# A change to a kernel

A Trainium2 kernel in raw Bass. Each change is traced through the code before it is run; then its result is given, and at the end why.

## The inputs

From the reference program:

~~~python
kernel_name = 'mk_seq_postln_d1_jaxref_r8_57fcf7'
~~~

The reference program's inputs, by name, type and shape:

~~~text
L0_attn_x: float32 [8, 1024, 128]
L0_attn_W_up: float32 [128, 512]
L0_attn_conv_w: float32 [4, 256]
L0_attn_conv_b: float32 [256]
L0_attn_Wq: float32 [64, 4, 4]
L0_attn_Wk: float32 [64, 4, 4]
L0_attn_Wv: float32 [64, 4, 4]
L0_attn_W_ig: float32 [768, 4]
L0_attn_b_ig: float32 [4]
L0_attn_W_fg: float32 [768, 4]
L0_attn_b_fg: float32 [4]
L0_attn_norm_w: float32 [256]
L0_attn_skip: float32 [256]
L0_attn_W_down: float32 [256, 128]
L0_ffn_gate_w: float32 [16, 128]
L0_ffn_ws_in: float32 [128, 128]
L0_ffn_vs_in: float32 [128, 128]
L0_ffn_ws_out: float32 [128, 128]
L0_ffn_e_win: float32 [16, 128, 64]
L0_ffn_e_vin: float32 [16, 128, 64]
L0_ffn_e_wout: float32 [16, 64, 128]
~~~

## The kernel

This version passes the check below. Parts that the changes do not touch are left out, as marked.

~~~python
from contextlib import ExitStack
import concourse.bass as bass
from concourse import mybir
F32 = mybir.dt.float32
F32R = mybir.dt.float32r
BF16 = mybir.dt.bfloat16
ALU = mybir.AluOpType
ACT = mybir.ActivationFunctionType
AX = mybir.AxisListType
P = 128
EPS_MIX = 1e-6
EPS_LN = 1e-5
NEG = -1e30
def mixer_moe_block(nc, x, W_up, conv_w, conv_b, Wq, Wk, Wv, W_ig, b_ig, W_fg, b_fg, norm_w, skip,
                    W_down, gate_w, ws_in, vs_in, ws_out, e_win, e_vin, e_wout, out):
    B, S, E = x.shape
    INNER = W_up.shape[1] // 2
    NH = b_ig.shape[0]
    DH = INNER // NH
    DV = DH + 1
    TAPS = conv_w.shape[0]
    HALO = TAPS - 1
    NP = INNER // P
    NX, _, HX = e_win.shape
    NJ = NX * HX // P
    TOPK = 4
    G = 512
    NC = G // P
    HALVES = S // G
    NG = B * HALVES
    CS = S // P
    R = B * NH
# ... lines 33 to 37 left out
    xt_d = nc.dram_tensor("xt_scratch", [NG, P, G], F32).ap()
    max_d = nc.dram_tensor("max_scratch", [NG, NH, G], F32).ap()
    inter_d = nc.dram_tensor("inter_scratch", [NG, NH, G], F32).ap()
    decay_d = nc.dram_tensor("decay_scratch", [NH, B, CS], F32).ap()
    with ExitStack() as ctx:
        def sb(name, shape, dt=F32):
            return ctx.enter_context(nc.sbuf_tensor(name, shape, dt))
        def sem(name):
            return ctx.enter_context(nc.semaphore(name))
# ... lines 47 to 50 left out
        bank = [ctx.enter_context(nc.psum_tensor(f"bank{i}", [P, 512], F32)) for i in range(8)]
        ident = sb("ident", [P, P])
# ... lines 53 to 66 left out
        out_hi = sb("out_hi", [P, NJ + 1, E], F32R)
        out_lo = sb("out_lo", [P, NJ + 1, E], F32R)
# ... lines 69 to 90 left out
        waited = sem("waited")
        block = ctx.enter_context(nc.Block())
# ... lines 93 to 98 stand in the diff
        w_up = sb1("w_up", [P, 2 * INNER])
        qkv_block = sb1("qkv_block", [P, 3, NP, P])
        rows = sb1("rows", [8, INNER])
        v_center = sb1("v_center", [P, NP, P])
        w_up_t = sb1("w_up_t", [P, NP, P])
        up_hi = sb1("up_hi", [P, 2 * INNER], F32R)
# ... lines 105 to 122 left out
        rows_a = sb("rows_a", [P, HALVES, P])
        own_max = sb("own_max", [P, HALVES, P])
        run_max = sb("run_max", [P, HALVES, P])
# ... lines 126 to 130 left out
        rows_w = sb("rows_w", [P, HALVES, P])
        rows_floor = sb("rows_floor", [P, HALVES, P])
        rows_inter = sb("rows_inter", [P, HALVES, P])
# ... lines 134 to 144 left out
        xact_stored = sems("xact_stored", HALVES)
        xt_stored = sems("xt_stored", HALVES)
        gate_x_mm = sems("gate_x_mm", HALVES)
        gate_mm = sems("gate_mm", HALVES)
        ends_mm, carry_mm = sem("ends_mm"), sem("carry_mm")
        act_scan = sem("act_scan")
# ... lines 151 to 173 stand in the diff
        nrm = sb("nrm", [P, NC, NH])
        nrm1 = sb("nrm1", [P, NC, NH])
        nrm2 = sb("nrm2", [P, NC, NH])
        var_h = sb("var_h", [P, NC, NH])
        r_h = sb("r_h", [P, NC, NH])
        half = sb("half", [P, NC * NH])
# ... lines 180 to 186 left out
        Y = sb("Y", [P, NC, E])
        yT = sb("yT", [P, G])
        yT_hi = sb("yT_hi", [P, G], F32R)
        yT_lo = sb("yT_lo", [P, G], F32R)
# ... lines 191 to 198 left out
        comb = sb("comb", [P, NC, NX])
        comb2 = sb("comb2", [P, NC, 2 * NX], F32R)
# ... lines 201 to 210 stand in the diff
        ve2 = sb("ve2", [P, NC])
        rs2 = sb("rs2", [P, NC])
        out_sb = sb("out_sb", [P, NC, E])
        xa_in, xT_in, x_res_in = sem("xa_in"), sem("xT_in"), sem("x_res_in")
        z_in = sem("z_in")
        max_in = sem("max_in")
        inter_in = sem("inter_in")
        out_stored = sem("out_stored")
        phase2_const = sem("phase2_const")
        arg_sub = sem("arg_sub")
# ... lines 221 to 238 left out
        Y_done = sem("Y_done")
        yT_mm, yT_out = sem("yT_mm"), sem("yT_out")
        yT_hi_done, yT_lo_done = sem("yT_hi_done"), sem("yT_lo_done")
        logit_mm, ge_done = sem("logit_mm"), sem("ge_done")
# ... lines 243 to 245 left out
        silu_done, h1_done = sem("silu_done"), sem("h1_done")
        bc_mm, h2_done = sem("bc_mm"), sem("h2_done")
# ... lines 248 to 253 stand in the diff
        def nth(g, per, i):
            return g * per + i + 1
        def alone(eng):
# ... lines 257 to 272 stand in the diff
            def load(dst, src, s):
                n[0] += 1
                sp.dma_start(dst, src).then_inc(s, 16)
# ... lines 276 to 299 left out
            def phase1(b):
                first, last = isinstance(b, int) and b == 0, isinstance(b, int) and b == B - 1
                for f in range(HALVES):
                    if not last:
                        sp.wait_ge(xt_mm[f], b + 1)
                        sp.dma_start(x_in[:, f], x_g[HALVES * b + HALVES + f]).then_inc(x_loaded[f], 16)
                    if isinstance(b, int) and HALVES * b + f < FFN_DMAS:
                        load(*ffn_loads[HALVES * b + f], ffn_w_in)
                    sp.wait_ge(xt_out[f], b + 1)
                    sp.dma_start(xt_d[HALVES * b + f], x_t[:, f]).then_inc(xt_stored[f], 16)
                    if f == 1:
                        store_xact(b, 0)
                    elif not first:
# ... lines 313 to 315 left out
                phase1(b)
            with sp.Fori(FFN_DMAS // HALVES, B - 1) as b:
# ... lines 318 to 323 stand in the diff
                for par in range(2):
                    sp.dma_start(inter_w[par * DH:(par + 1) * DH],
                                 inter_d[g].rearrange("(p two) t -> two p t", two=2)[par].partition_broadcast(DH)
# ... lines 327 to 368 stand in the diff
                    load_inter(g + 1)
# ... lines 370 to 387 stand in the diff
            pool.memset(ident[:], 0.0).then_inc(pool_const, 1)
            pool.memset(block_mask[:], 1.0).then_inc(pool_const, 1)
            pool.memset(center[:], -1.0 / DH).then_inc(pool_const, 1)
# ... lines 391 to 399 left out
            pool.affine_select(out=center[:, 0:DH], in_=center[:, 0:DH], compare_op=ALU.is_ge, fill=0.0,
                               base=DH - 1, pattern=[[0, DH]], channel_multiplier=-1).then_inc(pool_const, 1)
            pool.affine_select(out=center[:, DH:P], in_=center[:, DH:P], compare_op=ALU.is_ge, fill=0.0,
                               base=-DH, pattern=[[0, DH]], channel_multiplier=1).then_inc(pool_const, 1)
# ... lines 404 to 424 left out
            pool.tensor_copy(out_hi[:], out_w[:]).then_inc(in_split, 1)
            for m in range(2):
                pool.wait_ge(in_split, 1 + m)
# ... lines 428 to 437 stand in the diff
                if kp == par == 0:
                    pool.wait_ge(max_in, 16 * (g + 1))
                a_g = a_tok[:].rearrange("p b f k h -> p (b f) k h")[:, bass.ds(g, 1)].rearrange("p g k h -> p (g k) h")
                prev(pool, C_done[kp][par], g)
                pool.tensor_tensor(
# ... lines 443 to 446 left out
                    ALU.subtract).then_inc(arg_sub, 1)
            def arg_mask(g, kp, par):
                pool.wait_ge(arg_sub, nth(g, 4, 2 * kp + par))
# ... lines 450 to 453 left out
            def args(g, kp):
                for par in range(2):
                    arg_differences(g, kp, par)
                for par in range(2):
                    arg_mask(g, kp, par)
            def hidden_low(f, j):
# ... lines 460 to 470 stand in the diff
            def weigh_queries(g):
                pool.wait_ge(xa_in, 16 * (g + 1))
                pool.wait_ge(inter_in, 32 * (g + 1))
                prev(pool, u_mm[NC - 1], g)
                pool.tensor_tensor(qs[:], xa[:], inter_w[:], ALU.mult).then_inc(qs_done, 1)
            def mix(g, f):
                dec = decay[:].rearrange("p s (g k) -> p g k s", k=NC)[:, bass.ds(g, 1)].rearrange("p g k s -> p (g k) s")
                more = not (isinstance(g, int) and g == NG - 1)
                def keep_state(k):
# ... lines 480 to 483 left out
                    pool.tensor_tensor(kept[:], state[:], dec[:, k, :].unsqueeze(2).to_broadcast([P, NP, 2 * DV]),
                                       ALU.mult).then_inc(kept_done[k], 1)
                def normalised(kp):
                    c = slice(2 * kp, 2 * kp + 2)
                    pool.wait_ge(nrm_done[3], nth(g, 2, kp))
                    pool.tensor_tensor(r_h[:, c].rearrange("p k h -> p (k h)"), var_h[:, c].rearrange("p k h -> p (k h)"),
                                       half[:, 0:2 * NH], ALU.pow).then_inc(rh_done, 1)
                    pool.wait_ge(rh_done, nth(g, 2, kp))
                    pool.tensor_tensor(hn[:, c].rearrange("p k (h d) -> p (k h) d", d=DH),
                                       u_sb[:, c].rearrange("p k h d -> p (k h) d")[:, :, 0:DH],
                                       r_h[:, c].rearrange("p k h -> p (k h)").unsqueeze(2).to_broadcast([P, 2 * NH, DH]),
                                       ALU.mult).then_inc(hn_done, 1)
# ... lines 496 to 502 left out
                hidden_low(f, 1)
                if more:
                    arg_mask(g + 1, 0, 0)
# ... lines 506 to 518 stand in the diff
                    arg_mask(g + 1, 1, 1)
                for j in range(6, NJ + 1):
# ... lines 521 to 528 stand in the diff
                pool.wait_ge(ve2_done, f + 1)
                power(rs2[:], ve2[:], rs2_done)
# ... lines 531 to 546 stand in the diff
        @block.scalar
        def _(act):
            def copy(dst, src):
                return act.activation(dst, src, ACT.Copy)
            def phase1_xact(b, f):
                if not (isinstance(b, int) and b == 0):
                    act.wait_ge(xact_stored[f], 16 * b)
                    act.wait_ge(gate_mm[f], b)
# ... lines 555 to 612 left out
            def mix_front(g):
                for p in range(NP):
                    act.wait_ge(key_mm[p], g + 1)
                    prev(act, keytok_mm[1], g)
                    copy(keyT[:, p], bank[1 + p][:]).then_inc(key_out[p], 1)
                act.wait_ge(val_mm[0], g + 1)
                copy(vals[:, 0:2, :, 0:DH].rearrange("p k h d -> p (k h) d"),
                     bank[3][:].rearrange("p (q d) -> p q d", d=DH)).then_inc(val_out[0], 1)
            def decays(g, first=0, last=4):
                for q in range(first, last):
                    act.wait_ge(arg_masked, nth(g, 4, q))
                    d = D[:, q // 2, q % 2].rearrange("p k s t -> p (k s t)")
                    act.activation(d, d, ACT.Exp).then_inc(D_done, 1)
            def mix(g, f):
                if f is not None:
                    ffn_head(f)
                for j in range(NJ + 1):
                    if f is not None:
                        ffn_slot(f, j)
                    if j == 1:
                        act.wait_ge(xa_in, 16 * (g + 1))
                        prev(act, down_mm, g)
# ... lines 635 to 640 stand in the diff
                        if k == 0:
                            prev(act, hn_done, g, 2)
                        copy(u_sb[:, k].rearrange("p h d -> p (h d)"), bank[3][:, 0:NH * DV]).then_inc(u_out[k], 1)
                        if k % 2:
                            c = slice(k - 1, k + 1)
                            act.wait_ge(u_out[k], g + 1)
                            if k == 1:
                                prev(act, ssq_done, g, 2)
                            else:
                                act.wait_ge(ssq_done, nth(g, 2, 0))
                            act.activation(sq[:].rearrange("p k h d -> p (k h) d"),
                                           u_sb[:, c].rearrange("p k h d -> p (k h) d")[:, :, 0:DH],
                                           ACT.Square).then_inc(sq_done, 1)
                last = isinstance(g, int) and g == NG - 1
                if not last:
                    decays(g + 1, 0, 2)
                if f is not None:
# ... lines 658 to 672 stand in the diff
            def hidden_high(f, j):
                if j:
# ... lines 675 to 687 stand in the diff
                copy(oT[:], bank[7][:]).then_inc(oT_done, 1)
            def ffn_slot(f, j):
                if j == 2:
                    act.wait_ge(combT_mm, f + 1)
                    prev(act, bc_mm, f, NJ)
                    copy(combT[0:2 * NX], bank[6][0:2 * NX, :]).then_inc(combT_out, 1)
                if j:
                    hidden_high(f, j - 1) if j != 2 else None
                act.wait_ge(hin_mm, nth(f, NJ + 1, j))
                if j >= 2:
                    act.wait_ge(h1_done, nth(f, NJ + 1, j - 2))
                act.activation(s_in[:, j % 2], bank[4][:], ACT.Silu).then_inc(silu_done, 1)
                if j == 2:
                    hidden_high(f, 1)
            def ffn(f):
# ... lines 703 to 708 stand in the diff
            phase1(0)
            with act.Fori(1, B - 1) as b:
                phase1(b)
            phase1(B - 1)
            phase1_xact(B - 1, 1)
            act.preload_act_table_set("natural_log_exp_and_others")
            for f in range(HALVES):
                act.wait_ge(gate_mm[f], B)
            act.activation(abs_f[:].rearrange("p f t -> p (f t)"), bank[5][:, HALVES * P:], ACT.Abs,
                           bias=b_f[:]).then_inc(act_scan, 1)
            act.wait_ge(act_scan, 1)
            act.activation(exp_f[:], abs_f[:], ACT.Exp, scale=-1.0).then_inc(act_scan, 1)
            act.wait_ge(act_scan, 2)
# ... lines 722 to 734 stand in the diff
            act.wait_ge(dve_scan, DVE_SCAN)
            act.activation(rows_floor[:], rows_floor[:], ACT.Exp, scale=-1.0).then_inc(act_scan, 1)
            decays(0)
            groups(act, mix, ffn)
        @block.vector
        def _(dve):
# ... lines 741 to 743 left out
            dve.tensor_tensor(up_lo[:], w_up[:], up_hi[:].bitcast(F32), ALU.subtract).then_inc(up_split, 1)
# ... lines 745 to 818 left out
            i.then_inc(dve_scan, 1)
            dve.wait_ge(dve_scan, SCAN_MAX)
            last_max = run_max[:, :, P - 1]
            dve.tensor_scalar(neg_end[:], last_max, -1.0, None, ALU.mult).then_inc(dve_scan, 1)
            dve.tensor_tensor(flat_rows(rows_floor), flat_rows(lfc), flat_rows(run_max), ALU.add).then_inc(dve_scan, 1)
            def back(i, dst):
                dve.wait_ge(back_mm, i + 1)
                d = dst[:].rearrange("p b f k h -> p f k b h")
                s = bank[4 + i][:, 0:CS * R].rearrange("p (f k b h) -> p f k b h", f=HALVES, k=NC, b=B)
                for f in range(HALVES):
                    if dst is floor_tok:
                        j = dve.tensor_scalar(d[:, f], s[:, f], EPS_MIX, None, ALU.add)
                    else:
# ... lines 832 to 840 stand in the diff
            def val_evac(g):
                dve.wait_ge(val_mm[1], g + 1)
                dve.tensor_copy(vals[:, 2:4, :, 0:DH].rearrange("p k h d -> p (k h) d"),
                                bank[0][:].rearrange("p (q d) -> p q d", d=DH)).then_inc(val_out[1], 1)
            def weigh_scores(g, kp):
                for par in range(2):
                    dve.wait_ge(D_done, nth(g, 4, 2 * kp + par))
                    dve.wait_ge(score_mm[kp][par], g + 1)
                    if kp:
                        dve.wait_ge(u_mm[1], g + 1)
                    dve.tensor_tensor(C[:, par].rearrange("p k s t -> p (k s t)"), bank[1 + par][:],
                                      D[:, kp, par].rearrange("p k s t -> p (k s t)"), ALU.mult
                                      ).then_inc(C_done[kp][par], 1)
# ... lines 854 to 896 left out
            flat = lambda t: t[:].rearrange("p k e -> p (k e)")
            def statistics(g, src, st, mv, ve, st_s, mv_s, ve_s):
# ... lines 899 to 907 left out
                dve.tensor_scalar(ve[:], mv[:, :, 1], EPS_LN, None, ALU.add).then_inc(ve_s, 1)
# ... lines 909 to 912 left out
            def mixer_out(g):
                dve.wait_ge(down_mm, g + 1)
                dve.wait_ge(x_res_in, 16 * (g + 1))
                dve.tensor_tensor(flat(y1), bank[3][:], flat(x_res), ALU.add).then_inc(y1_done, 1)
                dve.wait_ge(y1_done, g + 1)
# ... lines 918 to 923 stand in the diff
                weigh_scores(g, 0)
            def mix(g, f):
                weigh_keys(g, 0)
                if f is not None:
                    routing(f, 0)
# ... lines 929 to 934 stand in the diff
                                routing(f, arg)
                        else:
# ... lines 937 to 953 stand in the diff
                if part == 0:
                    dve.wait_ge(ge_done, f + 1)
                    dve.tensor_scalar(ge1[:], ge[:], 1.0, None, ALU.add).then_inc(route, 1)
# ... lines 957 to 987 left out
            def hidden(f, j):
                dve.wait_ge(silu_done, nth(f, NJ + 1, j))
                dve.wait_ge(vin_mm, nth(f, NJ + 1, j))
                if j >= 3:
                    dve.wait_ge(h2_done, nth(f, NJ, j - 3))
                if j == 0:
                    prev(dve, h_lo_done, f, NJ + 1)
                    dst = h2[:, 0]
                else:
                    dst = h1[:, j % 2]
                dve.tensor_tensor(dst, s_in[:, j % 2], bank[5][:], ALU.mult).then_inc(h1_done, 1)
# ... lines 999 to 1009 stand in the diff
                if j >= 2:
                    weigh_hidden(f, j - 1)
                if j <= NJ and j != 2:
# ... lines 1013 to 1020 stand in the diff
                prev(dve, out_stored, f, 16)
                normalise(out_sb, z2, mv2, rs2, out_done)
            def ffn(f):
                routing(f, 0)
                for j in range(NJ + 2):
                    ffn_slot(f, j)
                    if j == 0:
# ... lines 1028 to 1035 stand in the diff
            groups(dve, mix, ffn)
        @block.tensor
        def _(pe):
# ... lines 1039 to 1135 left out
            def mix_front(g):
                mix_keys(g)
                mix_values(g)
            def mix_keys(g):
                pe.wait_ge(xa_in, 16 * (g + 1))
                for p in range(NP):
                    prev(pe, mixed_done[p], g)
                    pe.matmul(bank[1 + p][:], w_key[:, p], xa[:, p], start=True, stop=True).then_inc(key_mm[p], 1)
# ... lines 1144 to 1209 left out
            def down(g, half):
# ... lines 1211 to 1217 left out
                                      start=(p == 0), stop=(p == NP - 1))
                if half:
# ... lines 1220 to 1231 stand in the diff
            def ffn_in(f, j):
                for m, (done, free) in enumerate(((hin_mm, silu_done), (vin_mm, h1_done))):
                    if m and j >= 3:
                        combine_rows(f, j - 1)
                    if j:
# ... lines 1237 to 1243 stand in the diff
                    if j == 0 and m == 0:
                        pe.wait_ge(yT_lo_done, f + 1)
                    pe.matmul(o, in_hi[:, m, j], yT_lo[:], start=False, stop=True).then_inc(done, 1)
# ... lines 1247 to 1252 stand in the diff
            def combine_rows(f, j):
                if j > 1:
                    pe.wait_ge(h2_done, nth(f, NJ, j - 2))
                else:
                    pe.wait_ge(combT_out, f + 1)
                pe.matmul(bank[6][:], pair_rows[:, j - 1], combT[:], start=True, stop=True).then_inc(bc_mm, 1)
# ... lines 1259 to 1276 stand in the diff
                    combine_transposes(f)
                if j <= NJ:
                    ffn_in(f, j)
                if j == 2 or j == NJ + 1:
# ... lines 1281 to 1287 stand in the diff
                    ffn_head(f)
# ... lines 1289 to 1297 stand in the diff
                last = isinstance(g, int) and g == NG - 1
# ... lines 1299 to 1319 stand in the diff
            for k in range(NC):
# ... lines 1321 to 1333 stand in the diff
            groups(pe, mix, ffn)
PE_SLOT = {0: (("C", 0),), 1: (("C", 1), ("S", 1), ("K", 1)), 2: (("C", 2),), 3: (("C", 3),),
           6: (("H", None),), 8: (("D", 0),), 9: (("D", 1),)}
DVE_SLOT = {0: (("route", 1), ("S", 0), ("route", 2)), 1: (("S", 1), ("route", 3), ("C", 1), ("K", 1)), 2: (("S", 2), ("R", 0)),
            3: (("S", 3),), 4: (("R", 1),), 6: (("H", None),)}
U_SLOT = {0: 0, 1: 1, 2: 2, 3: 3}
IDENT = 7
CONSTS = 12
# ... lines 1342 to 1350 stand in the diff
        'L0_ffn_e_vin', 'L0_ffn_e_wout']
_OUTS = [((8, 1024, 128), 'float32')]
def kernel(**inputs):
# ... lines 1354 to 1358 left out
    arrays, args = {}, []
    for name in _INS:
        a = _np.ascontiguousarray(inputs[name])
        arrays[f"in_{name}_dram"] = a
        args.append(nc.dram_tensor(f"in_{name}_dram", a.shape, _mybir.dt.from_np(a.dtype), kind="ExternalInput").ap())
    for i, (shape, dtype) in enumerate(_OUTS):
        dt = _mybir.dt.from_np(_np.dtype(dtype))
        args.append(nc.dram_tensor(f"out_{i}_dram", shape, dt, kind="ExternalOutput").ap())
# ... lines 1367 to 1369 left out
~~~

## The check

Each version is built for the chip and then run in the instruction-level simulator with its race detector on. The run must end, and the outputs must be finite and agree with the reference within bounds. A version can fail by a data race, a semaphore race, a deadlock, NaN or inf, wrong values, a read of memory that it has not written, or a refusal by the build. The simulator fills memory that was never written with NaN and refuses most reads of bytes that still belong to an earlier tile.

## Change 1, to the kernel above

~~~diff
--- before.py
+++ after.py
@@ -93,6 +93,19 @@
         VEC_DMAS = 5
         MIXER_DMAS = 9
         FFN_DMAS = 6
+        xa = sb("xa", [P, NP, G])
+        silu_z = sb("silu_z", [P, NP, G])
+        xT2 = sb("xT2", [P, G])
+        keyT = sb("keyT", [P, NP, G])
+        vals = sb("vals", [P, NC, NH, DV])
+        max_b = sb("max_b", [P, NH, G])
+        D = sb("D", [P, 2, 2, 2, NP, P])
+        C = sb("C", [P, 2, 2, NP, P])
+        inter_w = sb("inter_w", [P, NP, G])
+        keys = sb("keys", [P, 2, INNER])
+        qs = sb("qs", [P, NP, G])
+        state = sb("state", [P, NP, 2 * DV])
+        kept = sb("kept", [P, NP, 2 * DV])
         p1 = ExitStack()
         def sb1(name, shape, dt=F32):
             return p1.enter_context(nc.sbuf_tensor(name, shape, dt))
@@ -151,23 +164,11 @@
         dve_scan = sem("dve_scan")
         back_mm = sem("back_mm")
         back_out = sem("back_out")
+        max_mm, inter_mm = sem("max_mm"), sem("inter_mm")
         max_stored = sem("max_stored")
         rows_stored = sem("rows_stored")
         decay_in = sem("decay_in")
-        xa = sb("xa", [P, NP, G])
-        silu_z = sb("silu_z", [P, NP, G])
-        xT2 = sb("xT2", [P, G])
-        keyT = sb("keyT", [P, NP, G])
-        vals = sb("vals", [P, NC, NH, DV])
-        max_b = sb("max_b", [P, NH, G])
-        D = sb("D", [P, 2, 2, 2, NP, P])
-        C = sb("C", [P, 2, 2, NP, P])
-        inter_w = sb("inter_w", [P, NP, G])
         x_res = sb("x_res", [P, NC, E])
-        keys = sb("keys", [P, 2, INNER])
-        qs = sb("qs", [P, NP, G])
-        state = sb("state", [P, NP, 2 * DV])
-        kept = sb("kept", [P, NP, 2 * DV])
         u_sb = sb("u_sb", [P, NC, NH, DV])
         sq = sb("sq", [P, 2, NH, DH])
         ssq = sb("ssq", [P, NC, NH])
@@ -201,10 +202,11 @@
         combT = sb("combT", [P, G], F32R)
         s_in = sb("s_in", [P, 2, G])
         h1 = sb("h1", [P, 2, G])
-        h2 = sb("h2", [P, 3, G])
-        h_hi = sb("h_hi", [P, 3, G], F32R)
-        h_lo = sb("h_lo", [P, 3, G], F32R)
+        h2 = sb("h2", [P, RB, G])
+        h_hi = sb("h_hi", [P, RB, G], F32R)
+        h_lo = sb("h_lo", [P, RB, G], F32R)
         oT = sb("oT", [P, G])
+        y_res = sb("y_res", [P, NC, E])
         z2 = sb("z2", [P, NC, E])
         st2 = sb("st2", [P, NC, 6])
         mv2 = sb("mv2", [P, NC, 2])
@@ -248,6 +250,7 @@
         h_hi_done, h_lo_done = sem("h_hi_done"), sem("h_lo_done")
         out_hi_mm, out_lo_mm = sem("out_hi_mm"), sem("out_lo_mm")
         oT_done, o_mm = sem("oT_done"), sem("o_mm")
+        y_kept = sem("y_kept")
         z2_done, st2_done, mv2_done, ve2_done = sem("z2_done"), sem("st2_done"), sem("mv2_done"), sem("ve2_done")
         rs2_done = sem("rs2_done")
         out_done = sem("out_done")
@@ -257,16 +260,20 @@
             eng.sem_inc(waited, 1)
         def groups(eng, mix, ffn):
             mix(0, None)
-            with eng.Fori(1, NG - 1) as g:
+            mix(1, 0)
+            with eng.Fori(2, NG - 2) as g:
                 mix(g, g - 1)
+            mix(NG - 2, NG - 3)
             mix(NG - 1, NG - 2)
             ffn(NG - 1)
+        def before(f):
+            return None if isinstance(f, int) and f == 0 else f - 1
+        def is_last(g, n=1):
+            return isinstance(g, int) and g >= NG - n
         def prev(eng, s, g, per=1):
             if isinstance(g, int) and g == 0:
                 return
             eng.wait_ge(s, g * per)
-        def prev2(eng, s, f):
-            eng.wait_ge(s, f + 1)
         @block.sync
         def _(sp):
             n = [0]
@@ -318,6 +325,8 @@
                 phase1(b)
             phase1(B - 1)
             store_xact(B - 1, 1)
+            sp.wait_ge(xt_stored[0], 16 * B)
+            sp.dma_start(xT2[:], xt_d[0]).then_inc(xT_in, 16)
             def load_max(g):
                 sp.dma_start(max_b[:], max_d[g].rearrange("h t -> (h t)").partition_broadcast(P)).then_inc(max_in, 16)
             def load_inter(g):
@@ -327,42 +336,37 @@
                                  ).then_inc(inter_in, 16)
             def load_xa(g):
                 sp.dma_start(xa[:], xact_d[g].rearrange("p (s t) -> p s t", t=G)[:, 0:NP]).then_inc(xa_in, 16)
+            sp.wait_ge(xact_stored[0], 16 * B)
+            load_xa(0)
             def load_z(g):
                 sp.dma_start(silu_z[:], xact_d[g].rearrange("p (s t) -> p s t", t=G)[:, NP:]).then_inc(z_in, 16)
-            for f in range(HALVES):
-                sp.wait_ge(xact_stored[f], 16 * B)
-                sp.wait_ge(xt_stored[f], 16 * B)
-                sp.wait_ge(gate_mm[f], B)
-            sp.dma_start(xT2[:], xt_d[0]).then_inc(xT_in, 16)
-            load_xa(0)
             def store_rows(dram, rows, s, f):
                 by_chunk = dram.rearrange("(b f) h (k t) -> f k b h t", f=HALVES, k=NC)
                 for k in range(NC):
                     sp.dma_start(by_chunk[f, k], rows[k * R:(k + 1) * R, f]).then_inc(s, 16)
-            sp.wait_ge(dve_scan, SCAN_MAX)
-            store_rows(max_d, run_max, max_stored, 0)
-            sp.wait_ge(max_stored, 16 * NC)
-            load_max(0)
-            sp.wait_ge(act_scan, SCAN_INTER)
-            store_rows(inter_d, rows_inter, rows_stored, 0)
+            load_z(0)
+            sp.wait_ge(act_scan, SCAN_DECAY_EXP)
             sp.dma_start(decay_d.rearrange("h b c -> b h c"), rows_decay[:]).then_inc(rows_stored, 16)
-            sp.wait_ge(rows_stored, 16 * (NC + 1))
-            load_inter(0)
+            sp.wait_ge(rows_stored, 16)
             for par in range(2):
                 for p in range(NP):
                     sp.dma_start(decay[par * DH:(par + 1) * DH, p, :],
                                  decay_d[2 * p + par].rearrange("b c -> (b c)").partition_broadcast(DH)
                                  ).then_inc(decay_in, 16)
-            load_z(0)
+            sp.wait_ge(dve_scan, SCAN_MAX)
+            sp.wait_ge(act_scan, SCAN_INTER)
+            for f in reversed(range(HALVES)):
+                store_rows(max_d, run_max, max_stored, f)
+                store_rows(inter_d, rows_inter, rows_stored, f)
+            for f in range(HALVES):
+                sp.wait_ge(xact_stored[f], 16 * B)
+                sp.wait_ge(xt_stored[f], 16 * B)
+                sp.wait_ge(gate_mm[f], B)
             sp.dma_start(x_res[:], x_g[0]).then_inc(x_res_in, 16)
-            store_rows(max_d, run_max, max_stored, 1)
-            store_rows(inter_d, rows_inter, rows_stored, 1)
             sp.wait_ge(max_stored, 16 * HALVES * NC)
             sp.wait_ge(rows_stored, 16 * (HALVES * NC + 1))
             def mix(g, f):
-                sp.wait_ge(arg_sub, nth(g, 4, 3))
-                if not (isinstance(g, int) and g == NG - 1):
-                    load_max(g + 1)
+                if not is_last(g):
                     sp.wait_ge(val_mm[1], g + 1)
                     sp.dma_start(xT2[:], xt_d[g + 1]).then_inc(xT_in, 16)
                     sp.wait_ge(qs_done, g + 1)
@@ -370,18 +374,26 @@
                     sp.wait_ge(skip_done, nth(g, NP, NP - 1))
                     sp.wait_ge(score_mm[1][1], g + 1)
                     load_xa(g + 1)
+                if f is not None and before(f) is not None:
+                    store(before(f))
+                if not is_last(g, 2):
+                    sp.wait_ge(arg_sub, nth(g + 1, 4, 3))
+                    load_max(g + 2)
+                if not is_last(g):
                     for p in range(NP):
                         sp.wait_ge(hs_done[p], g + 1)
                     load_z(g + 1)
-                if f is not None:
-                    store(f)
-                if not (isinstance(g, int) and g == NG - 1):
                     sp.wait_ge(y1_done, g + 1)
                     sp.dma_start(x_res[:], x_g[g + 1]).then_inc(x_res_in, 16)
             def store(f):
                 sp.wait_ge(out_done, f + 1)
                 sp.dma_start(out_g[f], out_sb[:]).then_inc(out_stored, 16)
-            groups(sp, mix, store)
+            sp.wait_ge(arg_sub, 4)
+            load_max(1)
+            def ffn(f):
+                store(f - 1)
+                store(f)
+            groups(sp, mix, ffn)
             sp.wait_ge(out_stored, 16 * NG)
         @block.gpsimd
         def _(pool):
@@ -428,10 +440,6 @@
                 pool.tensor_tensor(in_lo[:, m], in_w[:, m], in_hi[:, m].bitcast(F32), ALU.subtract).then_inc(in_split, 1)
             pool.wait_ge(in_split, 3)
             pool.tensor_tensor(out_lo[:], out_w[:], out_hi[:].bitcast(F32), ALU.subtract).then_inc(in_split, 1)
-            for f in range(HALVES):
-                pool.wait_ge(xact_stored[f], 16 * B)
-                pool.wait_ge(xt_stored[f], 16 * B)
-                pool.wait_ge(gate_mm[f], B)
             pool.memset(vals[:, :, :, DH:DV], 1.0).then_inc(phase2_const, 1)
             masked = pool.to_reg(NEG)
             def arg_differences(g, kp, par):
@@ -460,11 +468,11 @@
                 if f is None:
                     return
                 pool.wait_ge(h_hi_done, nth(f, NJ + 1, j))
-                if j >= 3:
-                    pool.wait_ge(out_lo_mm, nth(f, NJ + 1, j - 3))
+                if j >= RB:
+                    pool.wait_ge(out_lo_mm, nth(f, NJ + 1, j - RB))
                 else:
                     prev(pool, out_lo_mm, f, NJ + 1)
-                pool.tensor_tensor(h_lo[:, j % 3], h2[:, j % 3], h_hi[:, j % 3].bitcast(F32), ALU.subtract
+                pool.tensor_tensor(h_lo[:, j % RB], h2[:, j % RB], h_hi[:, j % RB].bitcast(F32), ALU.subtract
                                    ).then_inc(h_lo_done, 1)
             def power(dst, src, s):
                 pool.tensor_tensor(dst, src, half[:, 0:NC], ALU.pow).then_inc(s, 1)
@@ -506,13 +514,15 @@
                     arg_mask(g + 1, 0, 1)
                 keep_state(3)
                 hidden_low(f, 2)
+                normalised(0)
+                hidden_low(f, 3)
+                normalised(1)
+                if f is not None and before(f) is not None:
+                    norm_power(before(f))
+                hidden_low(f, 4)
                 if more:
                     arg_differences(g + 1, 1, 0)
                     arg_differences(g + 1, 1, 1)
-                hidden_low(f, 3)
-                normalised(0)
-                hidden_low(f, 4)
-                normalised(1)
                 hidden_low(f, 5)
                 if more:
                     arg_mask(g + 1, 1, 0)
@@ -521,8 +531,6 @@
                     hidden_low(f, j)
                 pool.wait_ge(ve1_done, g + 1)
                 power(rs1[:], ve1[:], rs1_done)
-                if f is not None:
-                    norm_power(f)
                 if more:
                     weigh_queries(g + 1)
             def norm_power(f):
@@ -531,16 +539,21 @@
             def ffn(f):
                 for j in range(NJ + 1):
                     hidden_low(f, j)
+                    if j == 3:
+                        norm_power(f - 1)
                 norm_power(f)
             pool.wait_ge(back_out, 1)
             args(0, 0)
+            weigh_queries(0)
+            args(0, 1)
             pool.wait_ge(back_out, BACK)
-            pool.memset(state[:], 0.0).then_inc(phase2_const, 1)
+            for f in range(HALVES):
+                pool.wait_ge(xact_stored[f], 16 * B)
+                pool.wait_ge(xt_stored[f], 16 * B)
+                pool.wait_ge(gate_mm[f], B)
             pool.memset(gext[:, :, NX:NX + TOPK], -1.0).then_inc(phase2_const, 1)
             pool.memset(half[:], -0.5).then_inc(phase2_const, 1)
             pool.memset(combT[:].bitcast(F32), 0.0).then_inc(phase2_const, 1)
-            weigh_queries(0)
-            args(0, 1)
             pool.wait_ge(decay_in, 16 * 2 * NP)
             pool.wait_ge(phase2_const, 5)
             groups(pool, mix, ffn)
@@ -635,6 +648,8 @@
                         for p in range(NP):
                             act.activation(mixed[:, p], xa[:, p], ACT.Copy, scale=vecs[:, p, VS:VS + 1]
                                            ).then_inc(skip_done, 1)
+                    if j == 5 and f is not None:
+                        keep_y(f)
                     if j in U_SLOT:
                         k = U_SLOT[j]
                         act.wait_ge(u_mm[k], g + 1)
@@ -658,15 +673,14 @@
                     hidden_high(f, NJ)
                 if not last:
                     decays(g + 1, 2, 4)
-                if f is not None:
-                    out_copy(f)
                 if not last:
                     mix_front(g + 1)
             def ffn_head(f):
                 act.wait_ge(yT_mm, f + 1)
-                prev2(act, z2_done, f)
-                copy(yT[:], bank[7][:]).then_inc(yT_out, 1)
-                copy(yT_hi[:], bank[7][:]).then_inc(yT_hi_done, 1)
+                copy(yT[:], bank[5][:]).then_inc(yT_out, 1)
+                copy(yT_hi[:], bank[5][:]).then_inc(yT_hi_done, 1)
+                if before(f) is not None:
+                    out_copy(before(f))
                 act.wait_ge(logit_mm, f + 1)
                 act.activation(ge[:].rearrange("p k e -> p (k e)"), bank[6][:, 0:NC * NX], ACT.Exp,
                                scale=-1.0).then_inc(ge_done, 1)
@@ -675,13 +689,17 @@
                     act.wait_ge(h2_done, nth(f, NJ, j - 1))
                 else:
                     act.wait_ge(h1_done, nth(f, NJ + 1, 0))
-                if j >= 3:
-                    act.wait_ge(out_hi_mm, nth(f, NJ + 1, j - 3))
-                    act.wait_ge(h_lo_done, nth(f, NJ + 1, j - 3))
+                if j >= RB:
+                    act.wait_ge(out_hi_mm, nth(f, NJ + 1, j - RB))
+                    act.wait_ge(h_lo_done, nth(f, NJ + 1, j - RB))
                 else:
                     prev(act, out_hi_mm, f, NJ + 1)
                     prev(act, h_lo_done, f, NJ + 1)
-                copy(h_hi[:, j % 3], h2[:, j % 3]).then_inc(h_hi_done, 1)
+                copy(h_hi[:, j % RB], h2[:, j % RB]).then_inc(h_hi_done, 1)
+            def keep_y(f):
+                act.wait_ge(Y_done, f + 1)
+                prev(act, z2_done, f)
+                copy(y_res[:], Y[:]).then_inc(y_kept, 1)
             def out_copy(f):
                 act.wait_ge(out_lo_mm, (f + 1) * (NJ + 1))
                 prev(act, o_mm, f)
@@ -703,6 +721,8 @@
                 ffn_head(f)
                 for j in range(NJ + 1):
                     ffn_slot(f, j)
+                    if j == 5:
+                        keep_y(f)
                 hidden_high(f, NJ)
                 out_copy(f)
             phase1_xt(0, 0)
@@ -722,13 +742,18 @@
             act.activation(log_f[:], exp_f[:], ACT.Ln, bias=1.0).then_inc(act_scan, 1)
             act.wait_ge(ends_mm, 1)
             copy(end_rows[:].rearrange("r k t f -> r (k t f)"), bank[7][0:R, 0:NC * 2 * HALVES]).then_inc(act_scan, 1)
-            mix_front(0)
             act.wait_ge(dve_scan, SCAN_DECAY)
             act.activation(rows_decay[:], rows_decay[:], ACT.Exp).then_inc(act_scan, 1)
             act.wait_ge(dve_scan, SCAN_MAX)
             for f in range(HALVES):
                 act.activation(rows_inter[:, f], run_max[:, f], ACT.Exp, scale=-1.0, bias=carry[:, f:f + 1]
                                ).then_inc(act_scan, 1)
+            act.wait_ge(max_mm, 1)
+            for h in (2, 3):
+                copy(max_b[:, h], bank[(1, 2, 3, 0)[h]][:]).then_inc(max_in, 4)
+            act.wait_ge(inter_mm, 1)
+            copy(inter_w[:, 0], bank[5][:]).then_inc(inter_in, 16)
+            mix_front(0)
             act.wait_ge(dve_scan, SCAN_MAX + 1)
             for f in range(HALVES):
                 act.activation(rows_w[:, f], rows_a[:, f], ACT.Exp, bias=neg_end[:, f:f + 1]).then_inc(act_scan, 1)
@@ -832,9 +857,13 @@
                         j = dve.tensor_copy(d[:, f], s[:, f])
                 j.then_inc(back_out, 1)
             back(0, a_tok)
+            dve.wait_ge(max_mm, 1)
+            for h in (0, 1):
+                dve.tensor_copy(max_b[:, h], bank[(1, 2, 3, 0)[h]][:]).then_inc(max_in, 4)
+            dve.wait_ge(inter_mm, 1)
+            dve.tensor_copy(inter_w[:, 1], bank[6][:]).then_inc(inter_in, 16)
             back(1, w_tok)
             back(2, floor_tok)
-            dve.sem_inc(z2_done, 1)
             all_tok = lambda t: t[:].rearrange("p b f k h -> p (b f) (k h)")
             def of_group(t, g):
                 return all_tok(t)[:, bass.ds(g, 1)].rearrange("p g (k h) -> p (g k) h", h=NH)
@@ -918,6 +947,7 @@
                 statistics(g, y1, st1, mv1, ve1, st1_done, mv1_done, ve1_done)
             def mixer_norm(g):
                 dve.wait_ge(rs1_done, g + 1)
+                prev(dve, y_kept, g)
                 normalise(Y, y1, mv1, rs1, Y_done)
             def mix_front(g):
                 val_evac(g)
@@ -929,6 +959,13 @@
                 for j in range(NJ + 2):
                     if f is not None:
                         ffn_slot(f, j)
+                    if f is not None and before(f) is not None:
+                        if j == 1:
+                            ffn_sum(before(f))
+                        elif j == 2:
+                            ffn_statistics(before(f))
+                        elif j == 6:
+                            ffn_norm(before(f))
                     for what, arg in DVE_SLOT.get(j, ()):
                         if what == "route":
                             if f is not None:
@@ -937,17 +974,13 @@
                             {"C": weigh_scores, "K": weigh_keys, "S": update_state, "R": head_scale}[what](g, arg) \
                                 if arg is not None else gate_heads(g)
                 mixer_out(g)
-                if f is not None:
-                    ffn_sum(f)
                 mixer_norm(g)
                 if not (isinstance(g, int) and g == NG - 1):
                     mix_front(g + 1)
                 yT_low(g)
-                if f is not None:
-                    ffn_norm(f)
             def yT_low(f):
                 dve.wait_ge(yT_hi_done, f + 1)
-                dve.tensor_tensor(yT_lo[:], bank[7][:], yT_hi[:].bitcast(F32), ALU.subtract).then_inc(yT_lo_done, 1)
+                dve.tensor_tensor(yT_lo[:], bank[5][:], yT_hi[:].bitcast(F32), ALU.subtract).then_inc(yT_lo_done, 1)
             def routing(f, part):
                 def after(n):
                     dve.wait_ge(route, f * ROUTE + n)
@@ -999,11 +1032,11 @@
             def weigh_hidden(f, j):
                 dve.wait_ge(h1_done, nth(f, NJ + 1, j))
                 dve.wait_ge(bc_mm, nth(f, NJ, j - 1))
-                if j >= 3:
-                    dve.wait_ge(h_lo_done, nth(f, NJ + 1, j - 3))
+                if j >= RB:
+                    dve.wait_ge(h_lo_done, nth(f, NJ + 1, j - RB))
                 else:
                     prev(dve, h_lo_done, f, NJ + 1)
-                dve.tensor_tensor(h2[:, j % 3], h1[:, j % 2], bank[6][:], ALU.mult).then_inc(h2_done, 1)
+                dve.tensor_tensor(h2[:, j % RB], h1[:, j % 2], bank[6][:], ALU.mult).then_inc(h2_done, 1)
             def ffn_slot(f, j):
                 if j == 2:
                     hidden(f, j)
@@ -1013,8 +1046,11 @@
                     hidden(f, j)
             def ffn_sum(f):
                 dve.wait_ge(o_mm, f + 1)
-                dve.tensor_tensor(flat(z2), bank[4][:], flat(Y), ALU.add).then_inc(z2_done, 1)
-                dve.wait_ge(z2_done, f + 2)
+                dve.wait_ge(y_kept, f + 1)
+                prev(dve, out_done, f)
+                dve.tensor_tensor(flat(z2), bank[6][:], flat(y_res), ALU.add).then_inc(z2_done, 1)
+            def ffn_statistics(f):
+                dve.wait_ge(z2_done, f + 1)
                 statistics(f, z2, st2, mv2, ve2, st2_done, mv2_done, ve2_done)
             def ffn_norm(f):
                 dve.wait_ge(rs2_done, f + 1)
@@ -1028,8 +1064,14 @@
                         routing(f, 1)
                         routing(f, 2)
                     elif j == 1:
+                        ffn_sum(f - 1)
                         routing(f, 3)
+                    elif j == 2:
+                        ffn_statistics(f - 1)
+                    elif j == 6:
+                        ffn_norm(f - 1)
                 ffn_sum(f)
+                ffn_statistics(f)
                 ffn_norm(f)
             mix_front(0)
             dve.wait_ge(phase2_const, 5)
@@ -1220,12 +1262,13 @@
                     i.then_inc(down_mm, 1)
             def ffn_head(f):
                 pe.wait_ge(Y_done, f + 1)
-                prev2(pe, z2_done, f)
+                prev(pe, h1_done, f, NJ + 1)
                 for k in range(NC):
-                    i = pe.transpose(bank[7][:, k * P:(k + 1) * P], Y[:, k], ident[:])
+                    i = pe.transpose(bank[5][:, k * P:(k + 1) * P], Y[:, k], ident[:])
                 i.then_inc(yT_mm, 1)
             def ffn_logits(f):
                 pe.wait_ge(yT_out, f + 1)
+                prev(pe, h2_done, f, NJ)
                 for k in range(NC):
                     i = pe.matmul(bank[6][:, k * NX:(k + 1) * NX], yT[:, k * P:(k + 1) * P], w_gate[:], start=True, stop=True)
                 i.then_inc(logit_mm, 1)
@@ -1237,7 +1280,6 @@
                         pe.wait_ge(free, nth(f, NJ + 1, j - 1))
                     elif m == 0:
                         pe.wait_ge(yT_hi_done, f + 1)
-                        prev2(pe, z2_done, f)
                     o = bank[4 + m][:]
                     pe.matmul(o, in_hi[:, m, j], yT_hi[:], start=True, stop=False)
                     pe.matmul(o, in_lo[:, m, j], yT_hi[:], start=False, stop=False)
@@ -1247,6 +1289,7 @@
             def combine_transposes(f):
                 pe.wait_ge(route, (f + 1) * ROUTE)
                 pe.wait_ge(ge_done, f + 1)
+                prev(pe, z2_done, f)
                 for k in range(NC):
                     i = pe.transpose(bank[6][0:2 * NX, k * P:(k + 1) * P], comb2[:, k].bitcast(F32), ident[:])
                 i.then_inc(combT_mm, 1)
@@ -1259,18 +1302,16 @@
             def ffn_out_high(f, j):
                 pe.wait_ge(h_hi_done, nth(f, NJ + 1, j))
                 if j == 0:
-                    pe.wait_ge(yT_hi_done, f + 1)
-                    pe.wait_ge(yT_lo_done, f + 1)
-                pe.matmul(bank[7][:], out_hi[:, j], h_hi[:, j % 3], start=(j == 0), stop=False)
-                pe.matmul(bank[7][:], out_lo[:, j], h_hi[:, j % 3], start=False, stop=False).then_inc(out_hi_mm, 1)
+                    prev(pe, oT_done, f)
+                pe.matmul(bank[7][:], out_hi[:, j], h_hi[:, j % RB], start=(j == 0), stop=False)
+                pe.matmul(bank[7][:], out_lo[:, j], h_hi[:, j % RB], start=False, stop=False).then_inc(out_hi_mm, 1)
             def ffn_out_low(f, j):
                 pe.wait_ge(h_lo_done, nth(f, NJ + 1, j))
-                pe.matmul(bank[7][:], out_hi[:, j], h_lo[:, j % 3], start=False, stop=(j == NJ)).then_inc(out_lo_mm, 1)
+                pe.matmul(bank[7][:], out_hi[:, j], h_lo[:, j % RB], start=False, stop=(j == NJ)).then_inc(out_lo_mm, 1)
             def out_tokens(f):
                 pe.wait_ge(oT_done, f + 1)
-                pe.wait_ge(silu_done, (f + 1) * (NJ + 1))
                 for k in range(NC):
-                    i = pe.transpose(bank[4][:, k * P:(k + 1) * P], oT[:, k * P:(k + 1) * P], ident[:])
+                    i = pe.transpose(bank[6][:, k * P:(k + 1) * P], oT[:, k * P:(k + 1) * P], ident[:])
                 i.then_inc(o_mm, 1)
             def ffn_slot(f, j):
                 if j == 2:
@@ -1281,7 +1322,7 @@
                     combine_rows(f, j - 1)
                 if 2 <= j <= NJ + 2:
                     ffn_out_high(f, j - 2)
-                if j >= 3:
+                if 3 <= j <= NJ + 2:
                     ffn_out_low(f, j - 3)
             def mix(g, f):
                 if f is not None:
@@ -1289,9 +1330,12 @@
                 key_tokens(g, 0)
                 if f is not None:
                     ffn_logits(f)
-                for j in range(NJ + 4):
+                for j in range(NJ + 3):
                     if f is not None:
                         ffn_slot(f, j)
+                    if j == 0 and f is not None and before(f) is not None:
+                        pe.wait_ge(ge_done, f + 1)
+                        out_tokens(before(f))
                     for what, arg in PE_SLOT.get(j, ()):
                         {"S": scores, "K": key_tokens, "C": chunk, "D": down}[what](g, arg) \
                             if arg is not None else head_transposes(g)
@@ -1299,21 +1343,29 @@
                 if not last:
                     mix_keys(g + 1)
                 if f is not None:
-                    out_tokens(f)
+                    ffn_out_low(f, NJ)
                 if not last:
                     mix_values(g + 1)
             def ffn(f):
                 ffn_head(f)
                 ffn_logits(f)
-                for j in range(NJ + 4):
+                for j in range(NJ + 3):
                     ffn_slot(f, j)
+                    if j == 0:
+                        pe.wait_ge(ge_done, f + 1)
+                        out_tokens(f - 1)
+                ffn_out_low(f, NJ)
                 out_tokens(f)
-            mix_keys(0)
+            def back(n):
+                for f in range(HALVES):
+                    i = pe.transpose(bank[4 + n][:, f * P:(f + 1) * P], (rows_a, rows_w, rows_floor)[n][:, f], ident[:])
+                i.then_inc(back_mm, 1)
             pe.wait_ge(dve_scan, 6)
             for k in range(NC):
                 i = pe.matmul(bank[7][0:R, k * 2 * HALVES:(k + 1) * 2 * HALVES], ident[:, k * R:(k + 1) * R],
                               ends[:].rearrange("p t f -> p (t f)"), start=(k == 0), stop=True, skip_group_check=True)
             i.then_inc(ends_mm, 1)
+            back(0)
             pe.wait_ge(dve_scan, 8)
             pe.wait_ge(act_scan, 4)
             carried = carry_rows[:, 0:CS].rearrange("r (f k) -> r k f", f=HALVES)
@@ -1321,13 +1373,29 @@
                 i = pe.matmul(bank[7][k * R:(k + 1) * R, NC * 2 * HALVES:NC * 2 * HALVES + HALVES], ident[0:R, 0:R],
                               carried[:, k], start=True, stop=True, skip_group_check=True)
             i.then_inc(carry_mm, 1)
+            pe.wait_ge(dve_scan, SCAN_MAX)
+            for h in range(NH):
+                for k in range(NC):
+                    i = pe.matmul(bank[(1, 2, 3, 0)[h]][:, k * P:(k + 1) * P],
+                                  ident[:, k * R + h:k * R + h + 1].to_broadcast([P, P]), run_max[:, 0],
+                                  start=True, stop=True)
+            i.then_inc(max_mm, 1)
+            pe.wait_ge(act_scan, SCAN_INTER)
+            for p in range(NP):
+                for k in range(NC):
+                    for par in range(2):
+                        r = k * R + 2 * p + par
+                        i = pe.matmul(bank[5 + p][par * DH:(par + 1) * DH, k * P:(k + 1) * P],
+                                      ident[:, r:r + 1].to_broadcast([P, DH]), rows_inter[:, 0],
+                                      start=True, stop=True)
+            i.then_inc(inter_mm, 1)
+            pe.wait_ge(max_in, 16)
+            mix_keys(0)
             mix_values(0)
-            for n, rows_n in enumerate((rows_a, rows_w, rows_floor)):
-                if n:
-                    pe.wait_ge(act_scan, SCAN_INTER + 2 + (n - 1))
-                for f in range(HALVES):
-                    i = pe.transpose(bank[4 + n][:, f * P:(f + 1) * P], rows_n[:, f], ident[:])
-                i.then_inc(back_mm, 1)
+            pe.wait_ge(inter_in, 32)
+            for n in (1, 2):
+                pe.wait_ge(act_scan, SCAN_INTER + 1 + n)
+                back(n)
             pe.wait_ge(ffn_w_in, 16 * FFN_DMAS)
             pe.wait_ge(in_split, 6)
             pe.wait_ge(pool_const, CONSTS + 3)
@@ -1342,9 +1410,11 @@
 SCAN_DECAY = 10
 SCAN_MAX = 12
 DVE_SCAN = 14
+SCAN_DECAY_EXP = 5
 SCAN_INTER = 7
 BACK = 3
 ROUTE = 11
+RB = 4
 _INS = ['L0_attn_x', 'L0_attn_W_up', 'L0_attn_conv_w', 'L0_attn_conv_b', 'L0_attn_Wq', 'L0_attn_Wk', 'L0_attn_Wv',
         'L0_attn_W_ig', 'L0_attn_b_ig', 'L0_attn_W_fg', 'L0_attn_b_fg', 'L0_attn_norm_w', 'L0_attn_skip',
         'L0_attn_W_down', 'L0_ffn_gate_w', 'L0_ffn_ws_in', 'L0_ffn_vs_in', 'L0_ffn_ws_out', 'L0_ffn_e_win',
~~~

### Trace

1. Inventory, in diff order.
- Thirteen buffers (`xa` to `kept`, `state` among them) move ahead of `p1 = ExitStack()`. `x_res` stays where it was.
- `max_mm`, `inter_mm`, `y_kept`, `y_res` are new. `h2`, `h_hi`, `h_lo` go from 3 slots to `RB` = 4.
- `groups` peels `mix(1, 0)` and `mix(NG - 2, NG - 3)`. `before` and `is_last` are new; `prev2` goes.
- sync: `xT2`, `xa`, `silu_z` loads of group 0 come earlier; `load_max(0)` and `load_inter(0)` go; decay is stored first; stores lag one group.
- gpsimd: the three phase-1 waits move down; `pool.memset(state[:], 0.0)` goes; `weigh_queries(0)` and `args(0, 1)` come earlier; `norm_power` lags.
- scalar: `max_b` and `inter_w` copies from banks 2, 3, 5 at the start (`max_b[:, 2]` reads bank 3, `max_b[:, 3]` reads bank 0); yT moves to bank 5; `keep_y`; `out_copy` lags.
- vector: `max_b` and `inter_w` copies, `z2_done` seed removed, `ffn_sum` reads bank 6 and `y_res`.
- tensor: yT in bank 5, output transposes in bank 6, broadcast matmuls, `back` split.

2. Sizes. G = 512, out is (8, 1024, 128), so B = 8, HALVES = 2, NG = 16, CS = 8. The `groups` loop gives mix(0), mix(1,0), Fori 2 to 13, mix(14,13), mix(15,14), ffn(15). Does `Fori(2, NG - 2)` leave a gap? The old form was `Fori(1, NG - 1)` followed by `mix(NG - 1, ...)`, an exclusive end, so 14 follows 13 and nothing is skipped.

3. Moved allocations. `vals`, `D`, `qs`, `xa`, `inter_w` are now written before phase 1 is known to be over. They lie outside `p1`, so they do not overlay its buffers. The phase-1 footprint cannot be totalled, since lines 105 to 122 and others are left out.

4. Group 0 maximum rows. PE waits `dve_scan` >= 12 and writes banks 1, 2, 3, 0. ACT copies h = 2, 3 and DVE h = 0, 1, each `then_inc(max_in, 4)`: 4 × 4 = 16. Pool waits `max_in` >= 16 and PE waits 16 before `mix_keys(0)` reuses banks 1 and 2. The next increment, from `load_max(1)`, sits behind `sp.wait_ge(arg_sub, 4)`, which needs both `args(0, 0)` and `args(0, 1)`, hence max_in 16 already. The two copy engines read different banks: ACT 3 and 0, DVE 1 and 2.

5. Inter rows. PE waits `act_scan` >= 7. ACT counts: Abs 1, Exp 2, Ln 3, end_rows 4, decay 5, inter 6 and 7. Banks 5 and 6 are written, then ACT and DVE copy them, 16 + 16 = 32. `back(1)` writes bank 5 only after `pe.wait_ge(inter_in, 32)`. The thresholds `SCAN_INTER + 1 + n` give 9 and 10, equal to the old `SCAN_INTER + 2 + (n - 1)`. Bank 4 is transposed by `back(0)` after `dve_scan` >= 6 and read by DVE after `back_mm` >= 1.

6. Is there a cycle in this startup? DVE needs back_mm 1, max_mm, inter_mm; PE produces them from dve_scan 12 and act_scan 7; ACT reaches 7 before it waits on max_mm. Then `mix_front(0)` on ACT waits key_mm, after PE's max_in 16. Pool's `args(0, 0)` needs back_out 1 and max_in 16; `weigh_queries(0)` needs xa_in 16 and inter_in 32. All of these progress.

7. Pool constants. The removed line is `pool.memset(state[:], 0.0).then_inc(phase2_const, 1)`. Increments of `phase2_const` in the old code: vals, state, gext, half, combT = 5. This matches `pool.wait_ge(phase2_const, 5)` and `dve.wait_ge(phase2_const, 5)`. In the new code they are vals 1, gext 2, half 3, combT 4. Does any added line supply a fifth? No `+` line of the diff names `phase2_const`. Could a hidden line supply it? Then the old code would have made six while its waits ask for five; the printed five account for the constant exactly. So the semaphore stops at 4.

8. Following that. Pool runs `args(0, 0)`, `weigh_queries(0)`, `args(0, 1)`, three memsets, then waits `decay_in` >= 64 (NP = 2, taking DH = 64) and halts at `phase2_const` >= 5. DVE runs `mix_front(0)` and halts at the same value before `groups(dve, mix, ffn)`. With no `mix(0, None)` on DVE there is no `y1_done`, `Y_done` or `out_done`. Sync halts in mix(0) at the latest at `sp.wait_ge(y1_done, 1)`, and `sp.wait_ge(out_stored, 16 * NG)` is never met.

9. Second consequence: `state` is never zeroed. Pool's `kept` multiplication reads it, but behind the stalled wait. PE's `chunk(0, 0)` is left out. Its inputs `qs_done` and `C_done[0][0]` can both arrive before the stall, since `mix_front(0)` on DVE calls `weigh_scores(g, 0)` ahead of its wait. If chunk reads `state` with no wait on the constants, it would meet unwritten bytes first. No `phase2_const` wait is printed at PE's entry to `groups`; whether one sits inside chunk is not visible.

10. Remaining places. Ring of 4: `h_lo` slot j % 4 waits `out_lo_mm` of j - 4, and `h2` waits `h_lo_done` of j - 4, which agree. Bank 6 chain: logits (`prev h2_done`), `ge_done`, `out_tokens(before)`, z2, `combine_transposes` with `prev(pe, z2_done, f)`. For f = 1 that is z2_done >= 1, produced at DVE slot j = 1 by `ffn_sum(0)`; PE's combine at its slot needs only that and routing. The `y_res` overwrite waits `prev(act, z2_done, f)`, and `Y` overwrite waits `prev(dve, y_kept, g)`: at g = 1, y_kept >= 1 comes from ACT's slot 5 in mix(1, 0). `ffn_out_high` at j = 0 waits `oT_done`, freeing bank 7. These hold.

11. Weighing. The missing fifth increment stops Pool and DVE on every schedule, from printed lines. The unwritten read of `state` by PE is possible earlier but depends on an unseen function. A space refusal cannot be shown. The forecast is a deadlock at `phase2_const` >= 5, with an uninitialised read as the alternative.

Verdict before the run: it deadlocks (chance of passing: 3 in 100).

### Result

The version deadlocked.

~~~text
DeadlockException: Deadlock detected!
simulate(): machine quiescent with 14 timeline(s) still parked — deadlock:
  The program has branches, so an instruction said to be still to come may never run.
  Core 0: PE is stuck at I-3932 (EventSemaphore, just before kernel.py:1235): phase2_const (Sem158) is 4 and must be >= 5. Everything found on this core that adds to it has run; PL I-417 (Memset, kernel.py:556) is the last in program order.
  Core 0: DVE is stuck at I-1884 (EventSemaphore, just before kernel.py:885): phase2_c
~~~

## Trying a fix

Steps 7 and 8 found this fault: PE is parked with `phase2_const` at 4 against 5, PL I-417 being the last increment, and DVE's entry is cut at `phase2_c`. Restoring the `state` memset supplies both the fifth increment and the initial zeros; lowering the waits would leave `state` unwritten.

~~~diff
--- before.py
+++ after.py
@@ -552,4 +552,5 @@
                 pool.wait_ge(xt_stored[f], 16 * B)
                 pool.wait_ge(gate_mm[f], B)
+            pool.memset(state[:], 0.0).then_inc(phase2_const, 1)
             pool.memset(gext[:, :, NX:NX + TOPK], -1.0).then_inc(phase2_const, 1)
             pool.memset(half[:], -0.5).then_inc(phase2_const, 1)
~~~

The five increments become `vals`, `state`, `gext`, `half` and `combT`, so the waits for 5 on Pool, DVE and PE can pass. `state` is already allocated outside `p1`, and its memset stands after the phase-1 waits, so no space is added and no phase-1 buffer is touched. The risk left is a second fault in the lagged output stage or the bank 5 and 6 reuse, which the stall kept from running; the printed waits there look complete. Chance of passing: 90 in 100.

The patched version passed the check.

The run confirms that the kernel now ends with outputs within bounds and no race reported; the patched version was not run on a chip. The patch cures the fault: it restores both the fifth increment and the zeros in `state`. Of the change, only the deletion of the `state` memset is taken back. The memset follows the three phase-1 waits, though `state` lies outside `p1`; beside the memset of `vals` would be an earlier place.

## Why change 1 failed

The deciding rule is arithmetic in the code, confirmed by the message: a wait for at least a count passes only if the increments left in the program reach it. Before the change the `state` memset gave both the fifth increment and the initial zeros. A chip would hang too: the debugging page of the Trainium skill lists unsatisfiable semaphore waits among the causes of a hang.

The trace in hindsight. Step 7 decided it, by counting five increments before and four after; step 8 named the halting waits on Pool and DVE. Step 1 is false in "copies from banks 2, 3, 5": with `bank[(1, 2, 3, 0)[h]]` for h in (2, 3), the scalar engine reads banks 3 and 0, and bank 5 for `inter_w`.

Step 9 left open whether PE waits on the constants. The message settles that it does, in a line left out, and no unwritten read was met first. The unzeroed `state` is real but was not reached; the patched version has the memset, so it does not have that fault. Step 3 left the space sum open, and the version was built, so it fitted. Step 10's later-group orders were not run in the failing version; they did run in the patched version, which passed.

To carry over. When a change deletes an instruction that carries `then_inc`, recount the increments of that semaphore against each wait's constant. If the instruction also initialised a buffer, find what initialises it now.
